# A change to a kernel

A Trainium2 kernel in Tile. Each change is traced through the code before it is run; then its result is given, and at the end why.

## The inputs

From the reference program:

~~~python
kernel_name = 'mk_seq_postln_d1_jaxref_r4_43dfb8'
~~~

The reference program's inputs, by name, type and shape:

~~~text
L0_attn_x: float32 [8, 1024, 256]
L0_attn_Wq: float32 [256, 1024]
L0_attn_bq: float32 [1024]
L0_attn_Wk: float32 [256, 1024]
L0_attn_bk: float32 [1024]
L0_attn_Wv: float32 [256, 1024]
L0_attn_bv: float32 [1024]
L0_attn_Wo: float32 [1024, 256]
L0_attn_bo: float32 [256]
L0_ffn_in_proj_w: float32 [768, 256]
L0_ffn_in_proj_b: float32 [768]
L0_ffn_out_proj_w: float32 [256, 256]
L0_ffn_out_proj_b: float32 [256]
L0_ffn_ln1_g: float32 [256]
L0_ffn_ln1_b: float32 [256]
L0_ffn_ln2_g: float32 [256]
L0_ffn_ln2_b: float32 [256]
L0_ffn_wg: float32 [256, 8]
L0_ffn_w1: float32 [8, 256, 1024]
L0_ffn_b1: float32 [8, 1024]
L0_ffn_w2: float32 [8, 1024, 256]
L0_ffn_b2: float32 [8, 256]
~~~

## The kernel

This version passes the check below. Parts that the changes do not touch are left out, as marked.

~~~python
from contextlib import ExitStack
import concourse.bass as bass
import concourse.tile as tile
from concourse import mybir
from concourse.masks import make_identity, make_upper_triangular
from concourse._compat import with_exitstack
FP = mybir.dt.float32
BF = mybir.dt.bfloat16
I32 = mybir.dt.int32
ET = mybir.EngineType
AF = mybir.ActivationFunctionType
ALU = mybir.AluOpType
AX = mybir.AxisListType
PSUM = bass.MemoryType.PSUM
P = 128
D = 256
DC = D // P
H1, C1 = 16, 64
HID = H1 * C1
L, N = 8, 1024
NT = L * N // P
NJ = N // P
# ... lines 23 to 28 stand in the diff
def fused_kernel(ctx: ExitStack, tc: tile.TileContext, a: dict, out: bass.AP):
    nc = tc.nc
    const = ctx.enter_context(tc.tile_pool(name="const", bufs=1))
    small = ctx.enter_context(tc.tile_pool(name="small", bufs=4))
    ident = const.tile([P, P], FP, name="ident")
    make_identity(nc, ident)
    mhalf = const.tile([P, 1], FP, name="mhalf")
# ... lines 36 to 44 stand in the diff
        mv = small.tile([P, 2], FP, name="mv")
        nc.vector.bn_aggr(out=mv, in_=st)
        ve = small.tile([P, 1], FP, name="ve")
        nc.gpsimd.tensor_scalar(ve, mv[:, 1:2], EPS, None, ALU.add)
        rs = small.tile([P, 1], FP, name="rs")
        nc.gpsimd.tensor_tensor(rs, ve, mhalf, ALU.pow)
# ... lines 51 to 61 stand in the diff
    NR = 4
    with (
        tc.tile_pool(name="aw", bufs=1) as wp,
        tc.tile_pool(name="ax", bufs=2) as xp,
        tc.tile_pool(name="ae", bufs=8) as ep,
        tc.tile_pool(name="aone", bufs=1) as op,
        tc.tile_pool(name="apair", bufs=3, space=PSUM) as pq,
        tc.tile_pool(name="aps", bufs=1, space=PSUM) as pps,
        tc.manual_schedule(),
    ):
        xT_d = a["xT"].rearrange("(c p) t -> p c t", p=P)
        x_d = a["x"].rearrange("(t p) d -> p t d", p=P)
        xT_of = {}
        def load(t):
            xT = xp.tile([P, DC, P], FP, name="xT")
            nc.sync.dma_start(xT, xT_d[:, :, t * P : (t + 1) * P])
            xT_of[t] = xT
        load(0)
        w, bias = {}, {}
        for n in ("k", "q", "v"):
            w[n] = wp.tile([P, DC, HID], FP, name=f"w{n}")
            nc.sync.dma_start(w[n], a[f"W{n}"].rearrange("(c p) f -> p c f", p=P))
        for n in ("k", "q"):
            bias[n] = wp.tile([P, HID], FP, name=f"b{n}")
            nc.scalar.dma_start(bias[n], a[f"b{n}"].partition_broadcast(P))
        nc.vector.tensor_scalar(bias["q"], bias["q"], C1**-0.5, None, ALU.mult)
        bv = wp.tile([P, HID // P], FP, name="bv")
        nc.scalar.dma_start(bv, a["bv"].rearrange("(c p) -> p c", p=P), allow_slow_non_contiguous=True)
        wo = wp.tile([P, HID // P, D], FP, name="wo")
        nc.sync.dma_start(wo, a["Wo"].rearrange("(c p) d -> p c d", p=P))
        bo = wp.tile([P, D], FP, name="bo")
        nc.scalar.dma_start(bo, a["bo"].partition_broadcast(P))
        sel = wp.tile([P, 4, 32], BF, name="sel")
        late = wp.tile([P, 32], BF, name="late")
        tri = ep.tile([P, 2, 512], FP, name="e")[:, 0, 0:P]
        nc.gpsimd.memset(tri, -MASKED)
        nc.gpsimd.affine_select(
            out=tri, in_=tri, pattern=[[-1, P]], compare_op=ALU.is_gt, fill=0.0, base=0, channel_multiplier=1
# ... lines 100 to 118 left out
        for i in range(2):
            Ls.append(wp.tile([P, 16, 4, 32], FP, name=f"L{i}"))
# ... lines 121 to 132 left out
        wait = mybir.DependencyInfo(mybir.DependencyClass.Sync, mybir.DependencyReason.DATA)
# ... lines 134 to 140 left out
            ps = pps.tile([P, 512], FP, name="ps")
# ... lines 142 to 148 left out
            ps = pps.tile([P, 512], FP, name="ps")
# ... lines 150 to 165 left out
        def spread_v(t, ww, part):
            src = state["vT", t].rearrange("p i (w u a b) -> p i w u a b", w=2, u=4, a=4)
# ... lines 168 to 179 left out
            ps = pps.tile([P, 512], FP, name="ps")
# ... lines 181 to 220 left out
        def gather(r):
            one = nc.gpsimd.memset(event, 0.0)
            for _, dma in state["moved"]:
                tc.add_manual_dep(one.ins, dma.ins.name, wait, reason="operands")
            state["ready", r % 2] = one, state["moved"]
        def scores(t, c, which):
# ... lines 227 to 229 left out
            pair = [pq.tile([P, 2, 512], FP, name="pair") for _ in range(2)]
# ... lines 231 to 245 left out
            for x, h in enumerate(heads):
                for u in range(4):
# ... lines 248 to 257 left out
                    tc.add_manual_dep(one.ins, ready.ins.name, wait, reason="operands")
                    for part, dma in moved:
                        if part is None or part == u:
                            tc.declare_no_dep(one.ins, dma.ins, reason="waited for by the event")
# ... lines 262 to 267 left out
        def sums(t, c, which):
# ... lines 269 to 272 left out
            for x in range(2):
                h = 2 * which + x
                dst = ps[:, x * 256 : (x + 1) * 256].rearrange("p (b i) -> p b i", b=4)
                for u in range(4):
                    nc.tensor.matmul(
# ... lines 278 to 282 left out
                        skip_group_check=True,
                    )
                for u in range(4):
                    nc.tensor.matmul(
# ... lines 287 to 291 left out
                        skip_group_check=True,
# ... lines 293 to 317 left out
        def turn(t, half):
# ... lines 319 to 321 left out
            ps = pps.tile([P, 512], FP, name="ps")
# ... lines 323 to 355 left out
        after = {4: ("-", turn, 0), 5: ("-", turn, 1)}
# ... lines 357 to 373 left out
        def side(t, job):
# ... lines 375 to 377 left out
            tt = t + {"+": 1, "": 0, "-": -1, "--": -2}[which]
# ... lines 379 to 395 left out
        before = None
        for t in range(NT + 1):
            live, more = t < NT, t + 1 < NT
            for c in range(8):
                if live:
                    scores(t, c, 2)
                if c % 2 == 1 and (live and c < 7 or more):
                    gather((c + 1) // 2 % 4)
                if before is not None:
                    sums(*before, 1)
                    before = None
                if c == 0 and more:
                    load(t + 1)
                if live and c % 2 == 0 and c < 6:
                    build(t, c // 2 + 1)
                elif c == 6 and more:
# ... lines 412 to 417 left out
                    scores(t, c, 0)
                side(t, between.get(c))
                if live:
                    scores(t, c, 1)
                    sums(t, c, 0)
                    before = (t, c)
                for job in fill_b.get(c, ()):
                    side(t, job)
# ... lines 426 to 432 stand in the diff
    NB = P // B
    with (
        tc.tile_pool(name="bw", bufs=1) as wp,
        tc.tile_pool(name="bgroup", bufs=2) as gp,
        tc.tile_pool(name="bx", bufs=3) as xp,
        tc.tile_pool(name="bwork", bufs=2) as kp,
        tc.tile_pool(name="bsc", bufs=2, space=PSUM) as p2,
        tc.tile_pool(name="bps", bufs=1, space=PSUM) as p1,
        tc.tile_pool(name="bfill", bufs=3, space=PSUM) as pf,
        tc.manual_schedule(),
    ):
        wi = wp.tile([P, DC, 3 * D], FP, name="wi")
        nc.scalar.dma_start(wi, a["in_wT"].rearrange("(c p) f -> p c f", p=P))
        bqk = wp.tile([P, 4], FP, name="bqk")
# ... lines 447 to 453 stand in the diff
        nc.sync.dma_start(wout, a["out_wT"].rearrange("(c p) f -> p c f", p=P))
        wg = wp.tile([P, DC, E], FP, name="wg")
# ... lines 456 to 466 stand in the diff
        nc.vector.memset(other, 0.0)
        for h in range(2):
# ... lines 469 to 479 stand in the diff
        def turn_x(j, l0):
            if l0 == 0:
                G["xT", j] = wp.tile([P, DC, NB, L, B], FP, name="xT")
                G["qk", j] = gp.tile([P, DC, 2, N], FP, name="qk")
            ps = pf.tile([P, 512], FP, name="fill")
            for l in range(2):
                for c in range(DC):
                    n = 2 * l + c
                    nc.tensor.transpose(
                        ps[:, n * P : (n + 1) * P], G["x", j][:, l0 + l, c * P : (c + 1) * P], ident
                    )
            for l in range(2):
                nc.vector.tensor_copy(
                    G["xT", j][:, :, :, l0 + l, :],
                    ps[:, l * D : (l + 1) * D].rearrange("p (c b n) -> p c b n", c=DC, n=B),
                )
        def project_qk(j, c, which, half):
            xT = G["xT", j].rearrange("p c b l n -> p c (b l n)")
            cols = slice(half * 512, half * 512 + 512)
            ch = which * DC + c
            ps = pf.tile([P, 512], FP, name="fill")
            for d in range(DC):
                nc.tensor.matmul(
                    ps, wi[:, d, ch * P : (ch + 1) * P], xT[:, d, cols], start=d == 0, stop=d == DC - 1
                )
            nc.scalar.activation(
                G["qk", j][:, c, which, cols],
                ps,
                AF.Identity,
                bias=bqk[:, ch : ch + 1],
                scale=1.0 if which else HW**-0.5,
            )
        def project_v(j, b0):
            xT = G["xT", j].rearrange("p c b l n -> p c b (l n)")
            if b0 == 0:
                G["v", j] = gp.tile([P, NB, D], FP, name="v")
            ps = pf.tile([P, 512], FP, name="fill")
# ... lines 517 to 531 left out
        def scores(j, c, ib):
# ... lines 533 to 535 left out
            for h in range(2):
                nc.tensor.matmul(
# ... lines 538 to 542 left out
                    skip_group_check=True,
                )
            for b in range(4):
                cols = slice((4 * ib + b) * P, (4 * ib + b + 1) * P)
                for h in range(2):
                    nc.tensor.matmul(
# ... lines 549 to 553 left out
                        skip_group_check=True,
# ... lines 555 to 561 left out
        def weights(state, half):
            sc, mx, s, sm = state
            for g in range(4 * half, 4 * half + 4):
                nc.scalar.activation(
# ... lines 566 to 568 left out
                    bias=mx[:, g : g + 1],
                    accum_out=sm[:, g : g + 1],
                )
        def normed(state):
            sc, mx, s, sm = state
            nc.vector.reciprocal(sm, sm)
            nc.vector.tensor_tensor(s, s, sm[:, :, None].to_broadcast([P, 8, P]), ALU.mult)
        def turn_s(state):
            pt, s = state[0], state[2]
# ... lines 578 to 582 left out
        def weighted(j, c, ib, sT):
            if c == 0 and ib == 0:
                G["oT", j] = gp.tile([P, DC, L, P], FP, name="oT")
            ps = pf.tile([P, 512], FP, name="fill")
            for b in range(4):
                for h in range(2):
                    ch = (2 * c + h) * HW
                    nc.tensor.matmul(
                        ps[h * HW : (h + 1) * HW, b * P : (b + 1) * P],
                        G["v", j][:, 4 * ib + b, ch : ch + HW],
# ... lines 593 to 595 left out
                        skip_group_check=True,
                    )
            nc.scalar.copy(
                G["oT", j][:, c, :, 64 * ib : 64 * ib + 64].rearrange("p l (b n) -> p b l n", n=B),
                ps.rearrange("p (b l n) -> p b l n", b=4, n=B),
            )
        def residual(j, l0):
            xb = kp.tile([P, 2, D], FP, name="xb")
            nc.gpsimd.tensor_tensor(
                xb, G["x", j][:, l0 : l0 + 2, :], rows["out_b"][:, None, :].to_broadcast([P, 2, D]), ALU.add
            )
            return xb
        def output(j, l0):
            xb = residual(j, l0)
            ps = pf.tile([P, 512], FP, name="fill")
            for l in range(2):
                for c in range(DC):
                    nc.tensor.matmul(
                        ps[:, l * D : (l + 1) * D],
                        G["oT", j][:, c, l0 + l, :],
                        wout[:, c, :],
                        start=c == 0,
                        stop=c == DC - 1,
                    )
            r = kp.tile([P, 2, D], FP, name="r")
            nc.vector.tensor_tensor(r, ps.rearrange("p (l d) -> p l d", l=2), xb, ALU.add)
# ... lines 622 to 634 stand in the diff
            for l in range(2):
                for c in range(DC):
                    n = 2 * l + c
                    nc.tensor.transpose(
                        ps[:, n * P : (n + 1) * P], y[:, l, c * P : (c + 1) * P], ident
                    )
            yT = kp.tile([P, 4, P], FP, name="yT")
            nc.scalar.copy(yT, ps)
            G["yT", j, l0] = yT
        def logits(j, l0):
            yT = G["yT", j, l0]
            ps = pf.tile([P, 512], FP, name="fill")
            for l in range(2):
                for c in range(DC):
                    nc.tensor.matmul(
                        ps[:, l * E : (l + 1) * E],
                        yT[:, 2 * l + c, :],
                        wg[:, c, :],
# ... lines 653 to 659 stand in the diff
            nc.sync.dma_start(w1, a["w1T"][e, f0 : f0 + 2 * P, :].rearrange("(c p) d -> p c d", p=P))
            w2 = kp.tile([P, 2, D], FP, name="w2")
            nc.sync.dma_start(w2, a["w2"][e, f0 : f0 + 2 * P, :].rearrange("(c p) d -> p c d", p=P))
            G["we", e, piece] = w1, w2
        def expert(e, piece):
            w1, w2 = G["we", e, piece]
            if piece == 0:
                G["pw", e] = p1.tile([P, 512], FP, name="pw")
            pw = G["pw", e]
            for i in range(2):
                fc = piece * 2 + i
                for d in range(DC):
                    nc.tensor.matmul(
                        pw[:, d * D : (d + 1) * D],
                        w1[:, i, d * P : (d + 1) * P],
                        w2[:, i, :],
                        start=fc == 0 and d == 0,
                        stop=fc == FC - 1,
                        skip_group_check=True,
                    )
                nc.vector.scalar_tensor_tensor(
                    acc[:, e, :], w2[:, i, :], b1[:, fc, e : e + 1], acc[:, e, :], ALU.mult, ALU.add
# ... lines 682 to 691 stand in the diff
            N = nxt < NJ
            O = prv >= 0
            X = 0 <= j < NJ
            def put(part, ok, fn, *args):
                if ok:
                    o[part].append((fn, *args))
# ... lines 698 to 708 stand in the diff
            put(0, N, project_qk, nxt, 0, 0, 0)
            put(1, O, normal, prv, 2)
            put(1, O, turn_y, prv, 0)
            put(1, O, output, prv, 4)
            put(1, N, project_qk, nxt, 0, 0, 1)
            put(1, O, logits, prv, 0)
            put(1, O, normal, prv, 4)
            put(1, O, turn_y, prv, 2)
            put(1, X, expert, j, 1)
            put(1, N, project_v, nxt, 0)
            put(1, O, logits, prv, 2)
            put(1, N, project_qk, nxt, 0, 1, 0)
            put(2, O, turn_y, prv, 4)
            put(2, O, output, prv, 6)
            put(2, N, project_qk, nxt, 0, 1, 1)
            put(2, O, logits, prv, 4)
            put(2, O, normal, prv, 6)
            put(2, X, expert, j, 2)
            put(2, N, project_v, nxt, 2)
            put(2, N, project_qk, nxt, 1, 0, 0)
            put(2, N, project_v, nxt, 4)
            put(3, O, turn_y, prv, 6)
# ... lines 731 to 738 stand in the diff
        for j in range(-1, NJ + 1):
            if j < 0:
                load_x(0)
                load_x(1)
            parts = fills(j)
            for n in range(4):
                work = list(parts[n])
                def some(k):
                    for _ in range(k):
                        if work and not (n == 0 and before and work[0][0] is output):
                            fn, *args = work.pop(0)
# ... lines 750 to 760 stand in the diff
                    some(1)
                    weights(st, 0)
                if before:
                    sT = turn_s(before[3])
                    some(2 if live else 0)
                if live:
                    weights(st, 1)
                    normed(st)
                if before:
                    weighted(*before[:3], sT)
                before = None
                some(len(work))
                if live:
# ... lines 774 to 1039 stand in the diff
    from concourse.bass_utils import run_bass_kernel_spmd as run
    v = {n: np.asarray(x) for n, x in inputs.items()}
    at = {n[len("L0_attn_") :]: x for n, x in v.items() if n.startswith("L0_attn_")}
    ff = {n[len("L0_ffn_") :]: x for n, x in v.items() if n.startswith("L0_ffn_")}
    x = at["x"].reshape(L * N, D)
    arrays = {
        "x": x,
        "xT": x.T,
# ... lines 1048 to 1051 left out
        "in_b_v": ff["in_proj_b"][2 * D :],
        "out_wT": ff["out_proj_w"].T,
        "out_b": ff["out_proj_b"],
# ... lines 1055 to 1058 left out
        **{n: ff[n] for n in ("wg", "ln1_g", "ln1_b", "ln2_g", "ln2_b")},
# ... lines 1060 to 1065 left out
    aps = {
        n[len("in_") :]: nc.dram_tensor(n, w.shape, mybir.dt.from_np(w.dtype), kind="ExternalInput").ap()
        for n, w in arrays.items()
    }
    out = nc.dram_tensor("out", (L * N, D), FP, kind="ExternalOutput").ap()
    with tile.TileContext(nc) as tc:
        fused_kernel(tc, aps, out)
    r = run(nc, [arrays], core_ids=[0])
    return r.results[0]["out"].reshape(L, N, D)
~~~

## The check

Each version is built for the chip and then run in the instruction-level simulator with its race detector on. The run must end, and the outputs must be finite and agree with the reference within bounds. A version can fail by a data race, a semaphore race, a deadlock, NaN or inf, wrong values, a read of memory that it has not written, or a refusal by the build. The simulator fills memory that was never written with NaN and refuses most reads of bytes that still belong to an earlier tile. Tile gives a tile its slot at its first write; tiles of one tag take their slots in the order in which the code first writes them, while other ready work may be reordered; a deadlock over slots is found when the kernel is built.

## Change 1, to the kernel above

~~~diff
--- before.py
+++ after.py
@@ -23,6 +23,7 @@
 E, FF = 8, 1024
 FC = FF // P
 CAP = L * N // E
+RW = 2 * D + 1
 EPS = 1e-5
 MASKED = 1e30
 @with_exitstack
@@ -36,9 +37,7 @@
     nc.gpsimd.memset(mhalf, -0.5)
     dram = ctx.enter_context(tc.tile_pool(name="dram", bufs=1, space=bass.MemoryType.DRAM))
     x1_d = dram.tile([L * N, D], FP, name="x1_d")
-    y1_d = dram.tile([L * N, D], FP, name="y1_d")
-    disp_d = dram.tile([2 * E * CAP, D], FP, name="disp_d")
-    moe_d = dram.tile([E * CAP + 1, D], FP, name="moe_d")
+    rows_d = dram.tile([L * N, RW], FP, name="rows_d")
     def norm_scalars(r):
         st = small.tile([P, 6], FP, name="st")
         nc.vector.bn_stats(out=st, in_=r)
@@ -51,11 +50,37 @@
         return mv[:, 0:1], rs
     phase_a(tc, a, ident, x1_d, norm_scalars)
     late = ctx.enter_context(tc.tile_pool(name="late", bufs=1))
-    w12 = late.tile([P, DC, E, D], FP, name="w12")
-    bias = late.tile([P, E, D], FP, name="bias")
-    lg = late.tile([P, NT, E], FP, name="lg")
-    phase_b(tc, a, ident, x1_d, y1_d, disp_d, w12, bias, lg, norm_scalars)
-    phase_c(tc, a, ident, x1_d, y1_d, disp_d, moe_d, w12, bias, lg, norm_scalars, out)
+    keep = {
+        "w12": late.tile([P, DC, E, D], FP, name="w12"),
+        "acc": late.tile([P, E, D], FP, name="acc"),
+        "hot": late.tile([P, E, NT], FP, name="hot"),
+        "gain": late.tile([P, D], FP, name="gain"),
+        "red": late.tile([P, NT], FP, name="red"),
+    }
+    constants(nc, late, keep)
+    nc.scalar.dma_start(keep["gain"], a["ln2_g"].partition_broadcast(P))
+    phase_b(tc, a, ident, x1_d, rows_d, keep, norm_scalars)
+    phase_c(tc, ident, rows_d, keep, out)
+def constants(nc, late, keep):
+    def new(name, shape):
+        keep[name] = late.tile(shape, FP, name=name)
+        return keep[name]
+    def count(name, shape, pattern, base, step):
+        nc.gpsimd.iota(
+            new(name, shape), pattern=pattern, base=base, channel_multiplier=step, allow_small_or_imprecise_dtypes=True
+        )
+    nc.gpsimd.memset(new("ones", [P, P]), 1.0)
+    make_upper_triangular(nc, new("before", [P, P]), val=1.0, diag=False)
+    rank = new("rank", [P, E])
+    for e in range(E):
+        nc.gpsimd.memset(rank[:, e : e + 1], float(E - e))
+    carry = new("carry", [P, E, NT])
+    nc.gpsimd.memset(carry, 1.0)
+    nc.gpsimd.memset(carry[:, :, 0:1], 0.0)
+    count("first", [P, E], [[CAP, E]], 0, 0)
+    count("place", [P, NT], [[P, NT]], 0, 1)
+    count("column", [P, P], [[1, P]], 0, 0)
+    nc.gpsimd.memset(new("quarter", [P, 1]), 0.25 * EPS)
 def phase_a(tc, a, ident, x1_d, norm_scalars):
     nc = tc.nc
     G = 4
@@ -426,7 +451,7 @@
                 side(t, after.get(c))
         normal(NT - 1)
         store(NT - 1)
-def phase_b(tc, a, ident, x1_d, y1_d, disp_d, w12, bias, lg, norm_scalars):
+def phase_b(tc, a, ident, x1_d, rows_d, keep, norm_scalars):
     nc = tc.nc
     HW = 64
     B = P // L
@@ -447,7 +472,7 @@
         nc.scalar.dma_start(bqk, a["in_b_qk"].rearrange("(c p) -> p c", p=P))
         nc.vector.tensor_scalar(bqk[:, 0:2], bqk[:, 0:2], HW**-0.5, None, ALU.mult)
         rows = {}
-        for n in ("in_b_v", "out_b", "ln1_g", "ln1_b"):
+        for n in ("in_b_v", "out_b", "ln1_g", "ln1_b", "ln2_b"):
             rows[n] = wp.tile([P, D], FP, name=f"row_{n}")
             nc.scalar.dma_start(rows[n], a[n].partition_broadcast(P))
         wout = wp.tile([P, DC, D], FP, name="wout")
@@ -456,11 +481,9 @@
         nc.sync.dma_start(wg, a["wg"].rearrange("(c p) e -> p c e", p=P))
         b1 = wp.tile([P, FC, E], FP, name="b1")
         nc.sync.dma_start(b1, a["b1T"].rearrange("(c p) e -> p c e", p=P))
-        acc = wp.tile([P, E, D], FP, name="acc")
+        w12, acc = keep["w12"], keep["acc"]
         nc.gpsimd.memset(acc, 0.0)
         nc.sync.dma_start(acc[0:1].rearrange("p e d -> p (e d)"), a["b2"].rearrange("(o e) d -> o (e d)", o=1))
-        ones = wp.tile([P, P], FP, name="ones")
-        nc.gpsimd.memset(ones, 1.0)
         rep = wp.tile([P, L, B], BF, name="rep")
         other = wp.tile([P, L, B], BF, name="other")
         nc.vector.memset(rep, 0.0)
@@ -469,11 +492,11 @@
             r = slice(h * HW, h * HW + B)
             nc.vector.tensor_copy(rep[r], ident[r, None, r].to_broadcast([B, L, B]))
             nc.vector.tensor_scalar(other[r], rep[r], -1.0, MASKED, ALU.add, ALU.mult)
-        zeros = wp.tile([P, 1024], FP, name="zeros")
-        nc.gpsimd.memset(zeros, 0.0)
         G = {}
         x1_v = x1_d.rearrange("(l j p) d -> j p l d", p=P, j=NJ)
-        y1_v = y1_d.rearrange("(l j p) d -> j p l d", p=P, j=NJ)
+        rows_v = rows_d.rearrange("(l j p) d -> j p l d", p=P, j=NJ)
+        hot_v = keep["hot"].rearrange("p e (l j) -> p j l e", j=NJ)
+        red_v = keep["red"].rearrange("p (l j) -> p j l", j=NJ)
         def load_x(j):
             G["x", j] = xp.tile([P, L, D], FP, name="x")
             nc.sync.dma_start(G["x", j], x1_v[j])
@@ -622,13 +645,18 @@
             G["r", j, l0] = r, [norm_scalars(r[:, l, :]) for l in range(2)]
         def normal(j, l0):
             r, sc = G["r", j, l0]
-            y = kp.tile([P, 2, D], FP, name="y")
+            yx = kp.tile([P, 2, 2 * D], FP, name="yx")
+            y = yx[:, :, :D]
             G["y", j, l0] = y
             for l in range(2):
                 nc.vector.tensor_scalar(y[:, l, :], r[:, l, :], sc[l][0], sc[l][1], ALU.subtract, ALU.mult)
+            both = [P, 2, D]
             for n, op in (("ln1_g", ALU.mult), ("ln1_b", ALU.add)):
-                nc.gpsimd.tensor_tensor(y, y, rows[n][:, None, :].to_broadcast([P, 2, D]), op)
-            nc.sync.dma_start(y1_v[j][:, l0 : l0 + 2, :], y)
+                nc.gpsimd.tensor_tensor(y, y, rows[n][:, None, :].to_broadcast(both), op)
+            nc.gpsimd.tensor_tensor(
+                yx[:, :, D:], G["x", j][:, l0 : l0 + 2, :], rows["ln2_b"][:, None, :].to_broadcast(both), ALU.add
+            )
+            nc.sync.dma_start(rows_v[j][:, l0 : l0 + 2, : 2 * D], yx)
         def turn_y(j, l0):
             y = G["y", j, l0]
             ps = pf.tile([P, 512], FP, name="fill")
@@ -653,7 +681,33 @@
                         start=c == 0,
                         stop=c == DC - 1,
                     )
-            nc.vector.tensor_copy(lg.rearrange("p (l j) e -> p l j e", j=NJ)[:, l0 : l0 + 2, j, :], ps[:, : 2 * E].rearrange("p (l e) -> p l e", l=2))
+            if l0 == 0:
+                G["lg", j] = kp.tile([P, L, E], FP, name="lg")
+            nc.vector.tensor_copy(
+                G["lg", j][:, l0 : l0 + 2, :], ps[:, : 2 * E].rearrange("p (l e) -> p l e", l=2)
+            )
+        def over_experts(v):
+            return v[:, :, None].to_broadcast([P, L, E])
+        def exps(j):
+            lg = G["lg", j]
+            top = kp.tile([P, L], FP, name="top")
+            nc.vector.tensor_reduce(top, lg, AX.X, ALU.max)
+            nc.vector.tensor_tensor(lg, lg, over_experts(top), ALU.subtract)
+            nc.scalar.activation(lg, lg, AF.Exp)
+        def choice(j):
+            lg = G["lg", j]
+            total = kp.tile([P, L], FP, name="total")
+            nc.vector.tensor_reduce(total, lg, AX.X, ALU.add)
+            nc.vector.reciprocal(total, total)
+            nc.vector.tensor_tensor(lg, lg, over_experts(total), ALU.mult)
+            gate = kp.tile([P, L, 1], FP, name="gate")
+            nc.vector.tensor_reduce(gate[:, :, 0], lg, AX.X, ALU.max)
+            nc.sync.dma_start(rows_v[j][:, :, 2 * D :], gate, allow_slow_non_contiguous=True)
+            rank = keep["rank"][:, None, :].to_broadcast([P, L, E])
+            nc.vector.tensor_tensor(lg, lg, over_experts(gate[:, :, 0]), ALU.is_equal)
+            nc.vector.tensor_tensor(lg, lg, rank, ALU.mult)
+            nc.vector.tensor_reduce(red_v[:, j], lg, AX.X, ALU.max)
+            nc.vector.tensor_tensor(hot_v[:, j], rank, over_experts(red_v[:, j]), ALU.is_equal)
         def load_expert(e, piece):
             f0 = piece * 2 * P
             w1 = kp.tile([P, 2, D], FP, name="w1")
@@ -682,10 +736,6 @@
                 )
             if piece == 3:
                 nc.scalar.copy(w12[:, :, e, :], pw.rearrange("p (c d) -> p c d", c=DC))
-        def expert_bias(e):
-            ps = pf.tile([P, 512], FP, name="fill")
-            nc.tensor.matmul(ps[:, :D], ones, acc[:, e, :], start=True, stop=True)
-            nc.scalar.copy(bias[:, e, :], ps[:, :D])
         def fills(j):
             o = [[], [], [], []]
             nxt, prv = j + 1, j - 1
@@ -698,11 +748,9 @@
             put(0, N, turn_x, nxt, 0)
             put(0, N, turn_x, nxt, 2)
             put(0, N, turn_x, nxt, 4)
-            put(0, not N and O, expert_bias, prv)
             put(0, not N and X, expert, j, 0)
             put(0, O, output, prv, 0)
             put(0, N, turn_x, nxt, 6)
-            put(0, N and O, expert_bias, prv)
             put(0, O, output, prv, 2)
             put(0, N and X, expert, j, 0)
             put(0, O, normal, prv, 0)
@@ -731,8 +779,10 @@
             put(3, N, project_qk, nxt, 1, 0, 1)
             put(3, N, project_v, nxt, 6)
             put(3, O, logits, prv, 6)
+            put(3, O, exps, prv)
             put(3, X, expert, j, 3)
             put(3, N, project_qk, nxt, 1, 1, 0)
+            put(3, O, choice, prv)
             put(3, N, project_qk, nxt, 1, 1, 1)
             return o
         before = None
@@ -750,11 +800,6 @@
                             fn(*args)
                 live = 0 <= j < NJ
                 if live:
-                    if n < 2:
-                        z = (2 * j + n) * 512
-                        nc.sync.dma_start(
-                            disp_d[z : z + 512, :].rearrange("(p r) d -> p (r d)", p=P), zeros
-                        )
                     load_expert(j, n)
                     c, ib = divmod(n, 2)
                     st = scores(j, c, ib)
@@ -774,266 +819,270 @@
                     before = j, c, ib, st
                 if n == 2 and 0 <= j and j + 2 < NJ:
                     load_x(j + 2)
-def phase_c(tc, a, ident, x1_d, y1_d, disp_d, moe_d, w12, bias, lg, norm_scalars, out):
+def phase_c(tc, ident, rows_d, keep, out):
     nc = tc.nc
     ST = CAP // P
-    SH = 4
+    Q = 4
+    NQ = NT // Q
     with (
         tc.tile_pool(name="cone", bufs=1) as op,
         tc.tile_pool(name="cwork", bufs=4) as kp,
-        ExitStack() as stage,
-        tc.manual_schedule(engines={ET.PE, ET.Activation, ET.DVE, ET.SP}),
+        tc.tile_pool(name="crow", bufs=5) as gp,
+        tc.tile_pool(name="cnorm", bufs=3) as np_,
+        tc.tile_pool(name="cp", bufs=3, space=PSUM) as pp,
+        tc.tile_pool(name="cq", bufs=4, space=PSUM) as pq,
+        tc.manual_schedule(),
     ):
-        pp = stage.enter_context(tc.tile_pool(name="cp", bufs=3, space=PSUM))
-        p2 = stage.enter_context(tc.tile_pool(name="cps", bufs=3, space=PSUM))
-        ya = op.tile([P, NT, D], FP, name="ya")
-        xa = op.tile([P, NT, D], FP, name="xa")
-        for h in range(8):
-            ts = slice(8 * h, 8 * h + 8)
-            nc.sync.dma_start(ya[:, ts, :], y1_d.rearrange("(t p) d -> p t d", p=P)[:, ts, :])
-        rows = {}
-        for n in ("ln2_g", "ln2_b"):
-            rows[n] = op.tile([P, D], FP, name=f"row_{n}")
-            nc.scalar.dma_start(rows[n], a[n].partition_broadcast(P))
-        ones = op.tile([P, P], FP, name="ones")
-        nc.gpsimd.memset(ones, 1.0)
-        before = op.tile([P, P], FP, name="before")
-        make_upper_triangular(nc, before, val=1.0, diag=False)
-        rank = op.tile([P, E], FP, name="rank")
-        for e in range(E):
-            nc.gpsimd.memset(rank[:, e : e + 1], float(E - e))
-        carry = op.tile([P, E, NT], FP, name="carry")
-        nc.gpsimd.memset(carry, 1.0)
-        nc.gpsimd.memset(carry[:, :, 0:1], 0.0)
-        spare = op.tile([P, NT], FP, name="spare")
-        nc.gpsimd.iota(
-            spare, pattern=[[P, NT]], base=E * CAP, channel_multiplier=1, allow_small_or_imprecise_dtypes=True
+        hot, red, first, place = keep["hot"], keep["red"], keep["first"], keep["place"]
+        flat = hot.rearrange("p e t -> p (e t)")
+        def new(name, shape=(P, NT)):
+            return op.tile(list(shape), FP, name=name)
+        def tt(o, x, y, alu):
+            nc.vector.tensor_tensor(o, x, y, alu)
+        p_in = pp.tile([P, 512], FP, name="ps")
+        nc.tensor.matmul(p_in, keep["before"], flat, start=True, stop=True)
+        p_tot = pp.tile([P, 512], FP, name="ps")
+        nc.tensor.matmul(p_tot, keep["ones"], flat, start=True, stop=True)
+        slot = new("slot")
+        nc.vector.tensor_scalar(slot, red, -float(CAP), float(E * CAP), ALU.mult, ALU.add)
+        carry = keep["carry"].rearrange("p e t -> p (e t)")
+        upto = new("upto", (P, E, NT))
+        nc.vector.tensor_tensor_scan(upto.rearrange("p e t -> p (e t)"), carry, p_tot, 0.0, ALU.mult, ALU.add)
+        run = new("run", (P, E * NT))
+        tt(run, upto.rearrange("p e t -> p (e t)"), p_tot, ALU.subtract)
+        tt(run, run, p_in, ALU.add)
+        tt(run, run, flat, ALU.mult)
+        loc = new("loc")
+        nc.vector.tensor_reduce(loc, run.rearrange("p (e t) -> p t e", e=E), AX.X, ALU.add)
+        over = new("over")
+        nc.vector.tensor_scalar(over, loc, float(CAP), None, ALU.is_ge)
+        p_over = pp.tile([P, 512], FP, name="ps")
+        nc.tensor.matmul(p_over[:, :NT], keep["before"], over, start=True, stop=True)
+        nc.tensor.matmul(p_over[:, NT : 2 * NT], keep["ones"], over, start=True, stop=True)
+        tt(slot, slot, loc, ALU.add)
+        count = new("count", (P, E))
+        nc.vector.tensor_copy(count, upto[:, :, NT - 1])
+        free = new("free", (P, E))
+        nc.vector.tensor_scalar(free, count, -1.0, float(CAP), ALU.mult, ALU.add)
+        nc.vector.tensor_scalar(free, free, 0.0, None, ALU.max)
+        skip = new("skip", (P, E))
+        nc.vector.tensor_tensor_scan(skip, keep["ones"][:, :E], free, 0.0, ALU.mult, ALU.add)
+        tt(skip, skip, free, ALU.subtract)
+        shift = new("shift", (P, 1 + E))
+        nc.vector.memset(shift[:, 0:1], 0.0)
+        tt(shift[:, 1:], count, first, ALU.add)
+        tt(shift[:, 1:], shift[:, 1:], skip, ALU.subtract)
+        jump = new("jump", (P, E))
+        tt(jump, shift[:, 1:], shift[:, :E], ALU.subtract)
+        other = new("other")
+        nc.vector.tensor_tensor_scan(
+            other, keep["ones"][:, :NT], p_over[:, NT : 2 * NT], 0.0, ALU.mult, ALU.add
         )
-        zero = op.tile([1, D], FP, name="zero")
-        nc.gpsimd.memset(zero, 0.0)
-        nc.sync.dma_start(moe_d[E * CAP : E * CAP + 1, :], zero)
+        tt(other, other, p_over[:, NT : 2 * NT], ALU.subtract)
+        tt(other, other, p_over[:, :NT], ALU.add)
+        steps = run.rearrange("p (t e) -> p t e", e=E)
         ALL = [P, NT, E]
-        def over_experts(v):
-            return v[:, :, None].to_broadcast(ALL)
-        red = op.tile([P, NT], FP, name="red")
-        nc.vector.tensor_reduce(red, lg, AX.X, ALU.max)
-        nc.vector.tensor_tensor(lg, lg, over_experts(red), ALU.subtract)
-        nc.scalar.activation(lg, lg, AF.Exp)
-        nc.vector.tensor_reduce(red, lg, AX.X, ALU.add)
-        nc.vector.reciprocal(red, red)
-        nc.vector.tensor_tensor(lg, lg, over_experts(red), ALU.mult)
-        gate = op.tile([P, NT], FP, name="gate")
-        nc.vector.tensor_reduce(gate, lg, AX.X, ALU.max)
-        rank_all = rank[:, None, :].to_broadcast(ALL)
-        nc.vector.tensor_tensor(lg, lg, over_experts(gate), ALU.is_equal)
-        nc.vector.tensor_tensor(lg, lg, rank_all, ALU.mult)
-        nc.vector.tensor_reduce(red, lg, AX.X, ALU.max)
-        hot = op.tile([P, E, NT], FP, name="hot")
-        hot_t = hot.rearrange("p e t -> p t e")
-        nc.vector.tensor_tensor(hot_t, rank_all, over_experts(red), ALU.is_equal)
-        flat = hot.rearrange("p e t -> p (e t)")
-        p_in = pp.tile([P, 512], FP, name="ps")
-        nc.tensor.matmul(p_in, before, flat, start=True, stop=True)
-        p_tot = pp.tile([P, 512], FP, name="ps")
-        nc.tensor.matmul(p_tot, ones, flat, start=True, stop=True)
-        run = op.tile([P, E * NT], FP, name="run")
-        nc.vector.tensor_tensor_scan(
-            run, carry.rearrange("p e t -> p (e t)"), p_tot, 0.0, ALU.mult, ALU.add
+        tt(steps, other[:, :, None].to_broadcast(ALL), skip[:, None, :].to_broadcast(ALL), ALU.is_ge)
+        tt(steps, steps, jump[:, None, :].to_broadcast(ALL), ALU.mult)
+        total = new("total")
+        nc.vector.tensor_reduce(total, steps, AX.X, ALU.add)
+        tt(other, other, total, ALU.add)
+        tt(other, other, slot, ALU.subtract)
+        tt(other, other, over, ALU.mult)
+        tt(slot, slot, other, ALU.add)
+        high = new("high")
+        nc.vector.tensor_scalar(high, slot, 1.0 / P, -(P - 1) / (2.0 * P), ALU.mult, ALU.add)
+        nc.vector.tensor_scalar(high, high, 12582912.0, None, ALU.add)
+        nc.vector.tensor_scalar(high, high, -12582912.0, None, ALU.add)
+        low = new("low")
+        nc.vector.scalar_tensor_tensor(low, high, -float(P), slot, ALU.mult, ALU.add)
+        K = 8
+        p_tok = pq.tile([P, 512], FP, name="pr")
+        column = keep["column"]
+        for k in range(NT // K):
+            ts = slice(K * k, K * k + K)
+            is_low = np_.tile([P, K, P], FP, name="is_low")
+            tt(
+                is_low,
+                low[:, ts, None].to_broadcast([P, K, P]),
+                column[:, None, :].to_broadcast([P, K, P]),
+                ALU.is_equal,
+            )
+            is_high = np_.tile([P, K, NT], FP, name="is_high")
+            tt(
+                is_high,
+                high[:, ts, None].to_broadcast([P, K, NT]),
+                column[:, None, :NT].to_broadcast([P, K, NT]),
+                ALU.is_equal,
+            )
+            nc.gpsimd.tensor_tensor(is_high, is_high, place[:, ts, None].to_broadcast([P, K, NT]), ALU.mult)
+            for i in range(K):
+                t = K * k + i
+                nc.tensor.matmul(
+                    p_tok[:, :NT], is_low[:, i, :], is_high[:, i, :], start=t == 0, stop=t == NT - 1
+                )
+        token = op.tile([P, NT], I32, name="token")
+        nc.vector.tensor_copy(token, p_tok[:, :NT])
+        valid = new("valid", (P, E, ST))
+        tt(
+            valid,
+            place[:, None, :ST].to_broadcast([P, E, ST]),
+            count[:, :, None].to_broadcast([P, E, ST]),
+            ALU.is_lt,
         )
-        nc.vector.tensor_tensor(run, run, p_tot, ALU.subtract)
-        nc.vector.tensor_tensor(run, run, p_in, ALU.add)
-        nc.vector.tensor_tensor(run, run, flat, ALU.mult)
-        loc = op.tile([P, NT], FP, name="loc")
-        nc.vector.tensor_reduce(loc, run.rearrange("p (e t) -> p t e", e=E), AX.X, ALU.add)
-        keep = op.tile([P, NT], FP, name="keep")
-        nc.vector.tensor_scalar(keep, loc, float(CAP), None, ALU.is_lt)
-        nc.vector.tensor_scalar(red, red, -float(CAP), float(E * CAP), ALU.mult, ALU.add)
-        nc.vector.tensor_tensor(loc, loc, red, ALU.add)
-        place = op.tile([P, NT], FP, name="place")
-        nc.vector.tensor_tensor(place, loc, spare, ALU.subtract)
-        nc.vector.tensor_tensor(place, place, keep, ALU.mult)
-        nc.vector.tensor_tensor(place, place, spare, ALU.add)
-        to = op.tile([P, NT], I32, name="to")
-        nc.vector.tensor_copy(to, place)
-        nc.vector.tensor_scalar(loc, loc, -float(E * CAP), None, ALU.add)
-        nc.vector.tensor_tensor(loc, loc, keep, ALU.mult)
-        nc.vector.tensor_scalar(loc, loc, float(E * CAP), None, ALU.add)
-        back = op.tile([P, NT], I32, name="back")
-        nc.vector.tensor_copy(back, loc)
-        nc.vector.tensor_tensor(gate, gate, keep, ALU.mult)
-        wait = mybir.DependencyInfo(mybir.DependencyClass.Sync, mybir.DependencyReason.DATA)
+        valid = valid.rearrange("p e s -> p (e s)")
+        st = {}
+        moments = {}
         scattered = []
-        for t in range(NT):
-            one = nc.gpsimd.indirect_dma_start(
-                out=disp_d,
-                out_offset=bass.IndirectOffsetOnAxis(ap=to[:, t : t + 1], axis=0),
-                in_=ya[:, t, :],
-                in_offset=None,
-            )
-            for other in scattered:
-                tc.declare_no_dep(one.ins, other.ins, reason="rows of their own")
-            scattered.append(one)
-        disp_v = disp_d.rearrange("(e s p) d -> e p s d", p=P, s=SH)
-        moe_v = moe_d[0 : E * CAP, :].rearrange("(e s p) d -> e p s d", p=P, s=SH)
-        NH = E * ST // SH
-        ahead = {}
-        ep = stage.enter_context(tc.tile_pool(name="cexp", bufs=3))
-        def load(eh):
-            xe = ep.tile([P, SH, D], FP, name="xe")
-            got = nc.sync.dma_start(xe, disp_v[eh])
-            for other in scattered:
-                tc.add_manual_dep(got.ins, other.ins.name, wait, reason="slots of all tokens")
-            ahead[eh] = xe
-        def turned(eh, s):
-            xe = ahead[eh]
-            pt = p2.tile([P, 512], FP, name="pt")
+        gap = op.tile([1, 1], FP, name="gap")
+        def gather(q, i):
+            if i == 0:
+                st["g", q] = gp.tile([P, Q, RW], FP, name="g")
+            t = Q * q + i
+            nc.gpsimd.indirect_dma_start(
+                out=st["g", q][:, i, :],
+                out_offset=None,
+                in_=rows_d,
+                in_offset=bass.IndirectOffsetOnAxis(ap=token[:, t : t + 1], axis=0),
+            )
+        def turned(q, pair):
+            g = st["g", q]
+            pt = pp.tile([P, 512], FP, name="ps")
             for i in range(2):
                 for c in range(DC):
                     n = 2 * i + c
                     nc.tensor.transpose(
-                        pt[:, n * P : (n + 1) * P], xe[:, s + i, c * P : (c + 1) * P], ident
-                    )
-            xT = ep.tile([P, 4, P], FP, name="xT")
+                        pt[:, n * P : (n + 1) * P], g[:, 2 * pair + i, c * P : (c + 1) * P], ident
+                    )
+            xT = kp.tile([P, 4, P], FP, name="xT")
             nc.scalar.copy(xT, pt)
-            return xT
-        load(0)
-        load(1)
-        pairs = [(eh, s) for eh in range(NH) for s in range(0, SH, 2)]
-        following = turned(*pairs[0])
-        for n, (eh, s) in enumerate(pairs):
-            e = eh * SH // ST
-            xT = following
-            if n + 1 < len(pairs):
-                following = turned(*pairs[n + 1])
-            ts = slice(4 * eh, 4 * eh + 4)
-            xs = xa[:, ts, :]
-            if s == 0:
-                if eh + 2 < NH:
-                    load(eh + 2)
-                nc.sync.dma_start(xs, x1_d.rearrange("(t p) d -> p t d", p=P)[:, ts, :])
-                oe = ep.tile([P, SH, D], FP, name="oe")
-            ps = pp.tile([P, 512], FP, name="ps")
+            st["xT", q, pair] = xT
+        def product(q, pair):
+            e = Q * q // ST
+            xT = st["xT", q, pair]
+            pr = pq.tile([P, 512], FP, name="pr")
+            nc.tensor.matmul(
+                pr.rearrange("p (i d) -> p i d", i=2),
+                keep["ones"],
+                keep["acc"][:, e, None, :].to_broadcast([P, 2, D]),
+                start=True,
+                stop=False,
+                skip_group_check=True,
+            )
             for i in range(2):
                 for c in range(DC):
                     nc.tensor.matmul(
-                        ps[:, i * D : (i + 1) * D],
+                        pr[:, i * D : (i + 1) * D],
                         xT[:, 2 * i + c, :],
-                        w12[:, c, e, :],
-                        start=c == 0,
+                        keep["w12"][:, c, e, :],
+                        start=False,
                         stop=c == DC - 1,
-                    )
-            nc.vector.tensor_tensor(
-                oe[:, s : s + 2, :],
-                ps.rearrange("p (i d) -> p i d", i=2),
-                bias[:, e, None, :].to_broadcast([P, 2, D]),
-                ALU.add,
-            )
-            if s + 2 == SH:
-                nc.sync.dma_start(moe_v[eh], oe)
-                nc.vector.tensor_tensor(
-                    xs, xs, rows["ln2_b"][:, None, :].to_broadcast([P, 4, D]), ALU.add
+                        skip_group_check=True,
+                    )
+            st["pr", q, pair] = pr
+        def spread(q, k, i, row):
+            turn = q + 1 + k
+            if turn not in moments:
+                moments[turn] = kp.tile([P, 2, Q, 2], FP, name="mv"), set()
+            moments[turn][1].add(k)
+            s6 = kp.tile([P, 6], FP, name="s6")
+            nc.vector.bn_stats(out=s6, in_=row)
+            nc.vector.bn_aggr(out=moments[turn][0][:, k, i, :], in_=s6)
+        def blend(q, pair):
+            g, pr = st["g", q], st["pr", q, pair]
+            if pair == 0:
+                st["gate", q] = kp.tile([P, Q], FP, name="gate")
+                tt(st["gate", q], g[:, :, 2 * D], valid[:, Q * q : Q * q + Q], ALU.mult)
+                st["z", q] = np_.tile([P, Q, D], FP, name="z")
+            z = st["z", q]
+            for i in (2 * pair, 2 * pair + 1):
+                nc.vector.scalar_tensor_tensor(
+                    z[:, i, :],
+                    pr[:, (i % 2) * D : (i % 2 + 1) * D],
+                    st["gate", q][:, i : i + 1],
+                    g[:, i, :D],
+                    ALU.mult,
+                    ALU.add,
                 )
-        out_d = out.rearrange("(t p) d -> p t d", p=P)
-        Q = 4
-        st = {}
-        half = op.tile([P, 1], FP, name="half")
-        nc.gpsimd.memset(half, -0.5)
-        eps = op.tile([P, Q], FP, name="eps")
-        nc.gpsimd.memset(eps, EPS)
-        scale = {}
-        stage.close()
-        gp = stage.enter_context(tc.tile_pool(name="cg", bufs=4))
-        np_ = stage.enter_context(tc.tile_pool(name="cn", bufs=2))
-        dp = stage.enter_context(tc.tile_pool(name="cd", bufs=2))
-        ps = stage.enter_context(tc.tile_pool(name="cm", bufs=2, space=PSUM))
-        def fetch(q):
-            g = gp.tile([P, Q, D], FP, name="g")
-            for i in range(Q):
-                t = Q * q + i
-                nc.gpsimd.indirect_dma_start(
-                    out=g[:, i, :],
-                    out_offset=None,
-                    in_=moe_d,
-                    in_offset=bass.IndirectOffsetOnAxis(ap=back[:, t : t + 1], axis=0),
-                )
-            st["g", q] = g
-        def gates(q):
-            dg = dp.tile([P, Q, P], FP, name="dg")
-            for i in range(Q):
-                t = Q * q + i
-                nc.scalar.activation(dg[:, i, :], ident, AF.Copy, scale=gate[:, t : t + 1])
-            st["dg", q] = dg
-        def mix(name, q):
-            m = ps.tile([P, Q, D], FP, name=f"m{name}")
-            for i in range(Q):
-                t = Q * q + i
-                if name == "a":
-                    left, first, second = st["dg", q][:, i, :], st["g", q], ya
-                else:
-                    left, first, second = ident, st["n", q], xa
-                nc.tensor.matmul(
-                    m[:, i, :], left, first[:, i, :], start=i % 2 == 0, stop=False, skip_group_check=True
-                )
-                nc.tensor.matmul(
-                    m[:, i, :], ident, second[:, t, :], start=False, stop=True, skip_group_check=True
-                )
-            st[name, q] = m
-        def stats(name, q):
-            k, turn = ("ab".index(name), q + (1, 3)["ab".index(name)])
-            m = st[name, q]
-            mv = kp.tile([P, Q, 2], FP, name=f"mv{name}")
-            for i in range(Q):
-                s6 = kp.tile([P, 6], FP, name="s6")
-                nc.vector.bn_stats(out=s6, in_=m[:, i, :])
-                nc.vector.bn_aggr(out=mv[:, i, :], in_=s6)
-            if turn not in scale:
-                scale[turn] = kp.tile([P, 2, Q], FP, name="scale"), []
-            nc.vector.tensor_tensor(scale[turn][0][:, k, :], mv[:, :, 1], eps, ALU.add)
-            scale[turn][1].append(k)
-            st["mv" + name, q] = mv, scale[turn][0][:, k, :]
-        def power(turn):
-            if turn in scale:
-                rs, ks = scale[turn]
-                rs = rs[:, min(ks) : max(ks) + 1, :]
-                nc.gpsimd.tensor_tensor(rs, rs, half[:, 0:1, None].to_broadcast(list(rs.shape)), ALU.pow)
-        def offset(name, q):
-            mv, rs = st["mv" + name, q]
-            nm = kp.tile([P, Q], FP, name=f"nm{name}")
-            nc.vector.scalar_tensor_tensor(nm, mv[:, :, 0], -1.0, rs, ALU.mult, ALU.mult)
-            st["nm" + name, q] = nm, rs
-        def normed(name, q):
-            m, (nm, rs) = st[name, q], st["nm" + name, q]
-            n = np_.tile([P, Q, D], FP, name=f"n{name}")
+                spread(q, 0, i, z[:, i, :])
+        def roots(turn):
+            if turn in moments:
+                mv, ks = moments[turn]
+                mv = mv[:, min(ks) : max(ks) + 1]
+                h = kp.tile([P, 2, Q], FP, name="h")[:, : len(ks)]
+                nc.scalar.activation(h, mv[:, :, :, 1], AF.Sqrt, bias=keep["quarter"], scale=0.25)
+                st["h", turn] = mv, h, min(ks)
+        def scales(turn):
+            if turn in moments:
+                mv, h, k0 = st["h", turn]
+                n = mv.shape[1]
+                ve = kp.tile([P, 2, Q], FP, name="ve")[:, :n]
+                rs = kp.tile([P, 2, Q], FP, name="rs")[:, :n]
+                nm = kp.tile([P, 2, Q], FP, name="nm")[:, :n]
+                nc.vector.reciprocal(rs, h)
+                nc.vector.scalar_tensor_tensor(ve, mv[:, :, :, 1], EPS, rs, ALU.add, ALU.mult)
+                nc.vector.scalar_tensor_tensor(ve, ve, 0.25, h, ALU.mult, ALU.add)
+                nc.vector.reciprocal(rs, ve)
+                nc.vector.scalar_tensor_tensor(nm, mv[:, :, :, 0], -1.0, rs, ALU.mult, ALU.mult)
+                for k in range(n):
+                    st["scale", k0 + k, turn - 1 - k0 - k] = rs[:, k], nm[:, k]
+        def normed(k, q):
+            src, dst = st["zn"[k], q], np_.tile([P, Q, D], FP, name="no"[k])
+            rs, nm = st["scale", k, q]
             for i in range(Q):
                 nc.scalar.activation(
-                    n[:, i, :], m[:, i, :], AF.Identity, bias=nm[:, i : i + 1], scale=rs[:, i : i + 1]
+                    dst[:, i, :], src[:, i, :], AF.Identity, bias=nm[:, i : i + 1], scale=rs[:, i : i + 1]
                 )
-            if name == "a":
-                st["n", q] = n
-            else:
-                nc.sync.dma_start(out_d[:, Q * q : Q * q + Q, :], n)
-        def gain(q):
+            st["no"[k], q] = dst
+        def join(q):
             n = st["n", q]
-            nc.vector.tensor_tensor(n, n, rows["ln2_g"][:, None, :].to_broadcast([P, Q, D]), ALU.mult)
-        NQ = NT // Q
+            tt(n, n, keep["gain"][:, None, :].to_broadcast([P, Q, D]), ALU.mult)
+            tt(n, n, st["g", q][:, :, D : 2 * D], ALU.add)
+            for i in range(Q):
+                spread(q, 1, i, n[:, i, :])
+        def scatter(q, i):
+            t = Q * q + i
+            if scattered:
+                nc.gpsimd.memset(gap, 0.0)
+            one = nc.gpsimd.indirect_dma_start(
+                out=out,
+                out_offset=bass.IndirectOffsetOnAxis(ap=token[:, t : t + 1], axis=0),
+                in_=st["o", q][:, i, :],
+                in_offset=None,
+            )
+            for others in scattered:
+                tc.declare_no_dep(one.ins, others.ins, reason="rows of their own")
+            scattered.append(one)
         order = [
-            ((fetch,), -2),
-            ((gain,), 2),
-            ((mix, "a"), 0),
-            ((stats, "a"), 0),
-            ((offset, "a"), 1),
-            ((offset, "b"), 3),
-            ((gates,), -1),
-            ((normed, "a"), 1),
-            ((normed, "b"), 3),
-            ((mix, "b"), 2),
-            ((stats, "b"), 2),
+            (gather, -2, 0),
+            (gather, -2, 1),
+            (gather, -2, 2),
+            (roots, None),
+            (turned, -1, 0),
+            (turned, -1, 1),
+            (product, -1, 0),
+            (product, -1, 1),
+            (blend, 0, 0),
+            (scales, None),
+            (normed, 1, 0),
+            (blend, 0, 1),
+            (normed, 2, 1),
+            (join, 1),
+            (scatter, 2, 0),
+            (gather, -2, 3),
+            (scatter, 2, 1),
+            (scatter, 2, 2),
+            (scatter, 2, 3),
         ]
-        for q in range(-2, NQ + 3):
-            power(q)
-            for (fn, *name), d in order:
-                if 0 <= q - d < NQ:
-                    fn(*name, q - d)
+        for r in range(-2, NQ + 2):
+            for fn, d, *args in order:
+                if d is None:
+                    fn(r)
+                elif 0 <= r - d < NQ:
+                    if fn is normed:
+                        fn(*args, r - d)
+                    else:
+                        fn(r - d, *args)
 def kernel(**inputs):
     import numpy as np
     import concourse.bacc as bacc
~~~

### Trace

1. The hunks, in order.
   - `RW = 2 * D + 1` = 513.
   - `y1_d`, `disp_d` and `moe_d` give way to `rows_d` [8192, 513].
   - `keep` and `constants` replace the shared tiles and set up tables on Pool.
   - Phase b: row `ln2_b` is added, `acc` moves to `late`, and `ones` and `zeros` go. Views `rows_v`, `hot_v` and `red_v` appear. `y` becomes half of `yx`, and `normal` now reads `G["x", j]`.
   - `logits` fills a `lg` tile per j. `exps` and `choice` are new; `expert_bias` and the zero-fill DMAs go.
   - Phase c is rewritten: a slot permutation, a token table by matmul, gathers, a pipeline, and scatters to `out`. Pools are `cone` 1, `cwork` 4, `crow` 5, `cnorm` 3, and PSUM `cp` 3 and `cq` 4.

2. Space. `late` was 16384 + 8192 + 2048 bytes. It becomes 16384 + 8192 + 2048 + 1024 + 256, plus constants of about 3.9 KiB, so about 5 KiB more. `bw` loses 8192 + 512 + 4096 and gains 1024. `bwork` gains 2 × 2048 for `yx` and under 1 KiB of small tiles. Phase b therefore shrinks by about 2 KiB. Phase c: `crow` 5 × 8208 = 41040; `cnorm` 3 × (4096 + 2048 + 3 × 4096) = 55296; `cwork` about 9 KiB; `cone` about 7 KiB; `late` about 31 KiB. That is about 141 KiB, below the roughly 208 KiB usable. PSUM is 3 + 4 = 7 of 8 banks.

3. Is x still alive when `normal` reads it? `bx` has 3 buffers, so `load_x(j + 2)` takes the slot of j-1. The last read of x[j-1] is `put(2, O, normal, prv, 6)`. Part 2 ends with `some(len(work))`, and `load_x` follows that. For j=0 there is no prv; for j=5, x[4] is read in part 2 before x[7] is loaded. Closed.

4. Slots of `yx` (2 buffers). `normal(4)` comes after `turn_y(0)` and `normal(6)` after `turn_y(2)`. `turn_y(2)` is in part 1 and `turn_y(4)` opens part 2, so at most two are live. The store on SP was already an accessor of `y`. Closed.

5. Logits. `lg` is created at l0=0 and filled for l0 = 0, 2, 4, 6. `logits, prv, 6` precedes `exps`, and `exps` precedes `choice`. The gate is the maximum of the same bits tested by `is_equal`, so the equality is exact. `gate` keeps its value while `lg` is overwritten. `hot_v[:, j]` for j=0..7 covers l*8+j, hence all 64 columns, and `red_v` likewise. `rows_v` with columns :512 and 512: covers every word of `rows_d` before the gathers, whose `in_=rows_d` names the whole tile.

6. Removed names. `ones`, `zeros` and `y1_v` have no other use in the printed lines of phase b; the body of `project_v` is left out. The bias now comes from `keep["ones"]` times `acc[:, e]`, the same sum over partitions. `acc` is still cleared and loaded before the expert updates. The zeroed `disp_d` is not needed if every slot gets a token; step 7 tests that.

7. Permutation. `slot` = -1024*(8-e) + 8192 = 1024e, then plus `loc`. The strict upper triangle gives ranks within a tile, and the scan minus `p_tot` gives earlier tiles. `carry` is 0 at t=0, so each expert restarts. Overflow token n needs the n-th free slot. `free` = max(1024-count, 0), `skip` is its exclusive prefix, and shift[e] = count + first - skip. The jumps telescope from shift 0 to the last e with skip ≤ n. A full expert has free 0, so its successor shares its skip and overrides it. If the last expert is full, its skip equals all free slots, which exceeds every n. Total slots 8 × 1024 = 8192 equal the tokens, so this is a bijection. `steps` overwrites `run` only after `loc` was reduced.

8. Floor. slot/128 - 127/256 lies within 0.4961 of the floor and is exact in fp32. Adding 12582912 in its own instruction rounds on the write. Slot 0 gives 0; slot 127 gives 0.496, which rounds to 0; slot 8191 gives 63.496, which rounds to 63. `low` is 0..127. The matmul places t*128+p at [low, high], one nonzero per cell, so every token is an integer in 0..8191. No index is out of range or repeated, which answers the Trainium skill's warning (DMA page) that repeated scatter indices keep only one writer.

9. PSUM flags. `p_over` takes two single matmuls with `start=True` in one bank at disjoint columns. The second clears bits, not data, as the Trainium skill's PSUM page states, and neither accumulates further. In `product`, the bias matmul starts over all 512 columns and the rest use `start=False`, so they add. `p_tok` has one start. Every vector instruction takes at most one PSUM tensor, for example `tt(run, ..., p_tot)` and `scalar_tensor_tensor` with `pr` and `g`. Pool operands are all SBUF.

10. Pipeline, round r=0: gathers of q=2, products of q=1, blend of q=0. Live `pr` tiles: (0,0), (0,1), (1,0), (1,1), which is four slots of four. (1,0) takes a slot that `p_tok` or a blended tile has left. Middle round r=8: `product(9,0)` reuses pr(7,0), blended in round 7. `g` live: 7 (join), 8, 9, 10, four of five. `z`, `n` and `o` need two, two and one of three. Each wait points to earlier program order, so no slot cycle closes.

11. Moments. `blend(r)` has turn r+1, and `join(r-1)` has turn (r-1)+2 = r+1, the same tile. Turn 1 has ks={0} and reads only index 0. Turn 17 is made by `join(15)` in round 16, ks={1}, k0=1, giving scale key (1, 15), used by `normed(1, 15)` in round 17, the last. The unwritten halves of `mv` are sliced away.

12. Arithmetic. h = sqrt(0.25v + 0.25eps) = s/2; ve = 0.25*(v+eps)*2/s + s/2, a Newton step to sqrt(v+eps); rs is its reciprocal. `join` gives n*gain + x1 + ln2_b, the same sum as the old `mix "b"`. `valid` compares 128s+p with count, so overflow rows get gate 0, as the old zero row gave.

13. Are the scatters unordered against each other unsafely? `declare_no_dep` covers only other scatters, and step 8 gives disjoint rows. Their source `o` is still tracked by Tile, so `normed` waits before reuse. `gap` is written only and never read. Gathers read `rows_d`, scatters write `out`, with no overlap. `token` is written once before all of them.

14. Do the new operands stand? `keep["quarter"]` is [P, 1] SBUF used as a bias; the stride-0 moving operand gives 512 columns, one bank. The gate DMA has one-element runs with the slow flag set, slow but legal.

15. No failure was found. The riskiest new access is the scatter to `out` with dependencies declared away. It closes on the bijection of step 7, with `tt(slot, slot, other, ALU.add)` and the exact token table. What remains open is the builder's handling of the new broadcasts and mixed indirect DMAs. The forecast is a pass.

Verdict before the run: it passes the check (chance of passing: 84 in 100).

### Result

The version passed the check. It also gave the right result on a Trainium2 chip.

## Why change 1 passed

A near version produced NaN or inf:

~~~text
output 0 (8, 1024, 256): relative error nan (under 2e-2 is asked for); farthest at (0, 7, 0): nan for 0.5175392627716064; 8192 of 2097152 elements are not finite
~~~

From that version to this one:

~~~diff
--- before.py
+++ after.py
@@ -893,6 +893,6 @@
         high = new("high")
         nc.vector.tensor_scalar(high, slot, 1.0 / P, -(P - 1) / (2.0 * P), ALU.mult, ALU.add)
-        nc.vector.tensor_scalar(high, high, 8388608.0, None, ALU.add)
-        nc.vector.tensor_scalar(high, high, -8388608.0, None, ALU.add)
+        nc.vector.tensor_scalar(high, high, 12582912.0, None, ALU.add)
+        nc.vector.tensor_scalar(high, high, -12582912.0, None, ALU.add)
         low = new("low")
         nc.vector.scalar_tensor_tensor(low, high, -float(P), slot, ALU.mult, ALU.add)
~~~

The weakest place is the floor that splits each slot into `high` and `low`. It holds because of `nc.vector.tensor_scalar(high, high, 12582912.0, None, ALU.add)`: 12582912 is 1.5 · 2^23, and fp32 spacing is 1 on both sides of it. Every value of `high`, from -127/256 to 63.496, therefore rounds to the floor of slot/128.

The near version adds 8388608, which is 2^23, and just below that the spacing is 0.5. Slots 0 to 31 give values from -0.4961 to -0.2539. Those sums round to 8388607.5, so `high` becomes -0.5. From slot 32 (-0.2461) on, it is right.

-0.5 equals no entry of `column`, so `is_high` is all zero for these 32 tokens. Cells 0 to 31 of the first column of `token` stay 0. The scatters then write row 0 again, and 32 rows of `out` are never written. The simulator's NaN stays in 32 · 256 = 8192 elements, exactly the message's count. The exact match also implies that token 0 was not among the 32 lost.

The rule is fp32 spacing (arithmetic) applied to the code. The NaN fill is a stated rule of the check.

The trace in hindsight. The forecast was right. Step 8 decided it, with step 7: slot 0 gives -0.496 and rounds to 0, so the table is a bijection. It tested the right end but never named the spacing below the constant, which the near run shows to be the margin.

Step 10 is false in one detail. It says of round 0 "(1,0) takes a slot that `p_tok` or a blended tile has left". The `pr` tiles are first written in the order `p_tok`, (0,0), (0,1), (1,0), (1,1), so (1,0) takes the fourth, unused slot and (1,1) takes that of `p_tok`. The absence of a cycle stands.

The result settles the doubt of step 15 over broadcasts and indirect DMAs. The chip run gave the right result too. Step 6 rested partly on the left-out body of `project_v`.

To carry over. When a kernel floors by adding and subtracting a large fp32 constant, check the smallest, possibly negative, input against the spacing just below the constant. With 2^23 that spacing is 0.5, with 1.5 · 2^23 it is 1.
